# A change to a kernel

A Trainium2 kernel in Tile for eight cores. Each change is traced through the code before it is run; then its result is given, and at the end why.

## The inputs

From the reference program:

~~~python
kernel_name = 'mk_flamingo_gated_d1_seqx_r8_5dbd93'
~~~

The reference program's inputs, by name, type and shape, before any split over the cores:

~~~text
x: bfloat16 [8, 128, 256]
ctx_2048: bfloat16 [8, 128, 256]
g_xattn: bfloat16 [1]
g_ffn: bfloat16 [1]
L0_xattn_ssm_kernel: bfloat16 [16, 256]
L0_xattn_D: bfloat16 [16]
L0_ffn_w_norm: bfloat16 [256]
L0_ffn_w_router: bfloat16 [256, 32]
L0_ffn_w_gate: bfloat16 [32, 256, 176]
L0_ffn_w_up: bfloat16 [32, 256, 176]
L0_ffn_w_down: bfloat16 [32, 176, 256]
L0_ffn_sw_gate: bfloat16 [256, 704]
L0_ffn_sw_up: bfloat16 [256, 704]
L0_ffn_sw_down: bfloat16 [704, 256]
L0_ffn_w_shared_gate: bfloat16 [256, 1]
~~~

## The kernel

This version passes the check below.

~~~python
import numpy as np
import ml_dtypes
import concourse.bass as bass
from concourse import mybir
from concourse.libnrt import (
    PhysicalAddress,
    get_dma_mask_from_physical,
    logical_to_physical_core_id,
)
ACT = mybir.ActivationFunctionType
ALU = mybir.AluOpType
BF = mybir.dt.bfloat16
F32 = mybir.dt.float32
ALL8 = ("core_a", "core_b", "hbm")
NCORE = 8
P = 128
FR = mybir.dt.float32r
POOL = mybir.EngineType.Pool
SP = mybir.EngineType.SP
ACTE = mybir.EngineType.Activation
GROUP4 = ("core_b", "hbm")
def input_shard_spec():
    return {
        "x": (None, ALL8, None),
        "ctx_2048": (None, ALL8, None),
        "L0_xattn_ssm_kernel": (ALL8, None),
        "L0_xattn_D": (ALL8,),
        "L0_ffn_w_gate": (GROUP4, None, None),
        "L0_ffn_w_up": (GROUP4, None, None),
        "L0_ffn_w_down": (GROUP4, None, None),
    }
def _order_tables():
    b = np.arange(P) // 16
    r = np.arange(P) % 16
    before_b = b[:, None] < b[None, :]
    same_b = b[:, None] == b[None, :]
    before_r = r[:, None] < r[None, :]
    t = np.stack([before_b | (same_b & before_r), before_b | same_b, before_b], axis=1)
    return t.astype(np.float32).astype(ml_dtypes.bfloat16)
def kernel(tc, ins, outs):
    nc = tc.nc
    order_t = nc.inline_tensor(_order_tables(), name="order_tab")
    with (
        tc.sbuf_pool(name="sb", bufs=1) as sb,
        tc.psum_pool(name="ps", bufs=1) as ps,
        tc.tile_pool(name="dr", bufs=1, space=bass.MemoryType.DRAM) as dr,
    ):
        _body(tc, nc, ins, outs[0], sb, ps, order_t, dr)
def _arms(tc, engines):
    for arm in tc.SwitchCoreId(engines, n=128):
        chip = arm.logical - arm.logical % NCORE
        yield arm, arm.logical % NCORE, chip
def _to(arm, chip, rank):
    dst = logical_to_physical_core_id(chip + rank, arm.node_id_4)
    pa = PhysicalAddress.from_phys(dst)
    return pa, get_dma_mask_from_physical(arm.pa.phys, dst)
def _body(tc, nc, ins, out, sb, ps, order_t, dr):
    def S(shape, dt, name):
        return sb.tile(shape, dt, name=name)
    def bank(shape, dt=F32):
        return ps.tile(shape, dt, tag="bank", bufs=6, name="bank")
    def acc(shape, dt=F32):
        return ps.tile(shape, dt, tag="acc", bufs=2, name="acc")
    xin = S([P, 3, 2, P], BF, "xin")
    gm_all = S([P, NCORE, 64], BF, "gm_all")
    part_in = S([P, 3, 256], BF, "part_in")
    fin_dr = dr.tile([8, P, 256], BF, name="fin_dr")
    with tc.collective(
        replica_groups=[list(range(NCORE))],
        shared_outs=[xin[:], gm_all[:], part_in[:], fin_dr[:]],
        sems=6,
    ) as cc, tc.manual_schedule():
        _compute(tc, nc, ins, out, S, bank, acc, order_t, cc, xin, gm_all, part_in, fin_dr)
def _compute(tc, nc, ins, out, S, bank, acc, order_t, cc, xin, gm_all, part_in, fin_dr):
    s_x, s_g, s_f, s_f1, *s_p = cc.sems
    ksb = S([1, 2, P], BF, "ksb")
    d_sb = S([1, 2], BF, "d_sb")
    kpad = S([1, 256, 2], F32, "kpad")
    ctx_sb = S([P, 256], BF, "ctx_sb")
    x_sb = S([P, 256], BF, "x_sb")
    ta_bf = S([P, 2, P], BF, "ta_bf")
    ta = S([P, 2, P], FR, "ta")
    tb = S([P, P, 2], F32, "tb")
    ident = S([P, P], BF, "ident")
    ident32 = S([P, P], F32, "ident32")
    flip = S([P, P], BF, "flip")
    mhalf = S([P, 1], F32, "mhalf")
    warm = S([P, 512], BF, "warm")
    gts = S([P, 2], BF, "gts")
    tg = S([P, 2], F32, "tg")
    wn = S([P, 2], BF, "wn")
    wn32 = S([P, 2], F32, "wn32")
    wr = S([P, 2, 32], BF, "wr")
    wsg = S([P, 2, 1], BF, "wsg")
    rw = S([P, 2, 34], FR, "rw")
    order_sb = S([P, 3, P], BF, "order_sb")
    swg = S([P, 2, 704], BF, "swg")
    swu = S([P, 2, 704], BF, "swu")
    swd = S([P, 6, 256], BF, "swd")
    wg = S([P, 2, 8 * 176], BF, "wg")
    wu = S([P, 2, 8 * 176], BF, "wu")
    wd = S([P, 11, 256], BF, "wd")
    xT = S([P, 2, P], BF, "xT")
    xTr = S([P, 2, P], FR, "xTr")
    gm = S([P, 64], BF, "gm")
    part_out = S([P, 3, 256], BF, "part_out")
    fin = S([P, 256], BF, "fin")
    ksrc = ins["L0_xattn_ssm_kernel"]
    nc.sync.dma_start(out=ksb[:], in_=ksrc[:, 0:P].rearrange("(o h) l -> o h l", o=1))
    nc.scalar.dma_start(out=d_sb[:], in_=ins["L0_xattn_D"][:].rearrange("(o h) -> o h", o=1))
    nc.sync.dma_start(out=x_sb[:], in_=ins["x"][:, :, :].rearrange("b r l -> (b r) l"))
    nc.scalar.dma_start(out=ctx_sb[:], in_=ins["ctx_2048"][:, :, :].rearrange("b r l -> (b r) l"))
    wsrc = [
        (w[:].rearrange("p k (e f) -> p k e f", f=176)[:, k], ins[n][:, :, :].rearrange("e (p k) f -> p k e f", k=2)[:, k])
        for w, n in ((wg, "L0_ffn_w_gate"), (wu, "L0_ffn_w_up"))
        for k in range(2)
    ]
    k_ap = ksrc[:, :]
    nc.sync.dma_start(
        out=ta_bf[:], in_=bass.AP(k_ap.tensor, k_ap.offset + 1, [[1, P], [256, 2], [1, P]])
    )
    nc.sync.dma_start(out=wsrc[0][0][:, 0:4], in_=wsrc[0][1][:, 0:4])
    dum = S([1, 2], F32, "dum")
    nc.vector.memset(warm[:], 0.0)
    nc.vector.memset(dum[:], 0.0)
    nc.scalar.activation(dum[:, 0:1], dum[:, 1:2], ACT.Silu)
    nc.vector.memset(kpad[:, 0:P], 0.0)
    pid = nc.vector.partition_id()
    e0 = 8 * (pid % 4)
    nc.gpsimd.memset(ident32[:], 0.0)
    nc.gpsimd.affine_select(
        out=ident32[:], in_=ident32[:], compare_op=ALU.not_equal, fill=1.0, base=0,
        pattern=[[-1, P]], channel_multiplier=1,
    )
    nc.gpsimd.tensor_copy(ident[:], ident32[:])
    nc.gpsimd.memset(flip[:], 0.0)
    nc.gpsimd.affine_select(
        out=flip[:], in_=flip[:], compare_op=ALU.not_equal, fill=1.0, base=1 - P,
        pattern=[[1, P]], channel_multiplier=1,
    )
    nc.gpsimd.memset(mhalf[:], -0.5)
    def warm_up(n):
        wp = bank([P, 512])
        for _ in range(n):
            nc.tensor.matmul(wp[:], lhsT=warm[:, 0:P], rhs=warm[:], start=True, stop=True)
    def rsqrt(v, eps, nm):
        r = S([P, 1], F32, nm + "r")
        if eps is None:
            nc.gpsimd.tensor_tensor(r[:], v, mhalf[:], ALU.pow)
            return r
        t = S([P, 1], F32, nm + "t")
        nc.vector.tensor_scalar(t[:], v, eps, None, ALU.add)
        nc.gpsimd.tensor_tensor(r[:], t[:], mhalf[:], ALU.pow)
        return r
    nc.vector.tensor_copy(kpad[:, P:256].rearrange("o l h -> o h l"), ksb[:])
    nc.vector.tensor_add(kpad[:, P], ksb[:, :, 0], d_sb[:])
    w_at = []
    for d in range(4):
        reg = nc.vector.alloc_register(f"core{d}")
        if d:
            nc.vector.reg_alu(reg, pid, d, ALU.bitwise_xor)
        else:
            nc.vector.reg_mov(reg, pid)
        at = []
        for mul, add, top_val in ((8, 0, 56), (64, e0, 472)):
            r = nc.vector.alloc_register(f"at{d}_{mul}")
            nc.vector.reg_mul(r, reg, mul)
            if mul == 64:
                nc.vector.reg_add(r, r, add)
            at.append(nc.vector.snap(r, donate=True, min_val=0, max_val=top_val))
        w_at.append(at)
    p_ap = kpad[:]
    nc.sync.dma_start(
        out=tb[:].rearrange("m l h -> m (l h)"), in_=bass.AP(p_ap.tensor, p_ap.offset + 2 * P, [list(p_ap.ap[0]), [-2, P], [1, 2 * P]])
    )
    for i, n in enumerate(("g_xattn", "g_ffn")):
        nc.sync.dma_start(out=gts[:, i : i + 1], in_=ins[n][:].partition_broadcast(P))
    nc.sync.dma_start(out=wsrc[0][0][:, 4:8], in_=wsrc[0][1][:, 4:8])
    nc.sync.dma_start(out=wsrc[1][0], in_=wsrc[1][1])
    nc.sync.dma_start(out=wn[:], in_=ins["L0_ffn_w_norm"][:].rearrange("(p k) -> p k", k=2))
    nc.sync.dma_start(out=wr[:], in_=ins["L0_ffn_w_router"][:, :].rearrange("(p k) e -> p k e", k=2))
    nc.sync.dma_start(out=wsg[:], in_=ins["L0_ffn_w_shared_gate"][:, :].rearrange("(p k) e -> p k e", k=2))
    nc.sync.dma_start(out=wsrc[2][0], in_=wsrc[2][1])
    nc.sync.dma_start(out=wsrc[3][0], in_=wsrc[3][1])
    nc.sync.dma_start(out=order_sb[:], in_=order_t[:, :, :])
    mvq = S([P, 2], F32, "mvq")
    stq = S([P, 6], F32, "stq")
    nc.vector.bn_stats(stq[:], x_sb[:])
    nc.vector.bn_aggr(mvq[:], stq[:])
    rq = rsqrt(mvq[:, 1:2], 1e-5, "q")
    q_sb = S([P, 256], FR, "q_sb")
    nc.vector.tensor_scalar(q_sb[:], x_sb[:], mvq[:, 0:1], None, ALU.subtract)
    warm_up(7)
    kT = S([P, 2, P], BF, "kT")
    ktp = bank([P, 2, P], BF)
    for mc in range(2):
        nc.tensor.transpose(ktp[:, mc], ctx_sb[:, mc * P : (mc + 1) * P], ident[:])
    tap = bank([P, 2, P])
    nc.tensor.matmul(tap[:], lhsT=flip[:], rhs=ta_bf[:], start=True, stop=True)
    nc.vector.tensor_copy(kT[:], ktp[:])
    nc.scalar.copy(ta[:], tap[:])
    diagq = S([P, P], FR, "diagq")
    nc.scalar.activation(diagq[:], ident32[:], ACT.Copy, scale=rq[:])
    warm_up(3)
    kv = S([P, 2, 2, 512], FR, "kv")
    def products(eng, mc, h):
        kk = kT[:, mc].rearrange("p (b h i) -> p h b i", b=8, h=2)[:, h]
        eng.tensor_tensor(
            kv[:, mc, h].rearrange("p (b i j) -> p b i j", b=8, i=8),
            kk.unsqueeze(3).broadcast_to([P, 8, 8, 8]),
            kk.unsqueeze(2).broadcast_to([P, 8, 8, 8]),
            ALU.mult,
        )
    products(nc.vector, 0, 0)
    products(nc.gpsimd, 1, 0)
    products(nc.vector, 0, 1)
    products(nc.gpsimd, 1, 1)
    qtp = bank([P, 2, P])
    for lc in range(2):
        nc.tensor.matmul(qtp[:, lc], lhsT=q_sb[:, lc * P : (lc + 1) * P], rhs=diagq[:], start=True, stop=True)
    qT = S([P, 2, P], F32, "qT")
    nc.scalar.copy(qT[:], qtp[:])
    tbr = tb[:].bitcast(FR)
    z = S([P, 2, 8, P], FR, "z")
    identg = S([P, P], FR, "identg")
    xa = [acc([P, P]), acc([P, P])]
    cut = {(0, 0): (0, 8), (0, 1): (0, 4, 8), (1, 0): (0, 8), (1, 1): (0, 6, 8)}
    yps = {k: [bank([P, 8, j - i, 8]) for i, j in zip(c, c[1:])] for k, c in cut.items()}
    def conv(lc, h, mc):
        w = ta[:, h] if lc > mc else tbr[:, :, h]
        c = cut[lc, h]
        for y, i, j in reversed(list(zip(yps[lc, h], c, c[1:]))):
            rhs = kv[:, mc, h].rearrange("p (b ij) -> p b ij", b=8)[:, :, 8 * i : 8 * j]
            nc.tensor.matmul(y[:], lhsT=w, rhs=rhs, start=(mc == 0), stop=(mc == lc))
    def times_q(eng, lc, h, i0, i1):
        c = cut[lc, h]
        n = max(n for n in range(len(c) - 1) if c[n] <= i0)
        y = yps[lc, h][n][:, :, i0 - c[n] : i1 - c[n]]
        if eng is nc.gpsimd:
            y_sb = S([P, 8, i1 - i0, 8], F32, f"y{lc}{h}{i0}")
            nc.scalar.copy(y_sb[:], y)
            y = y_sb[:]
        eng.tensor_mul(
            z[:, lc].rearrange("p i (b h j) -> p h b i j", b=8, h=2)[:, h, :, i0:i1],
            y,
            qT[:, lc].rearrange("p (b h i) -> p h b i", b=8, h=2)[:, h, :, i0:i1]
            .unsqueeze(3).broadcast_to([P, 8, i1 - i0, 8]),
        )
    x1 = S([P, 2, P], F32, "x1")
    st1 = S([P, 2, 6], F32, "st1")
    mv1 = S([P, 2], F32, "mv1")
    def sum_i(lc, i0, i1):
        for i in range(i0, i1):
            nc.tensor.matmul(xa[lc][:], lhsT=z[:, lc, i], rhs=identg[:], start=False, stop=(i == 7))
    conv(0, 0, 0)
    conv(1, 0, 0)
    conv(0, 1, 0)
    conv(1, 0, 1)
    for lc in range(2):
        nc.tensor.matmul(
            xa[lc][:], lhsT=ident[:], rhs=x_sb[:, lc * P : (lc + 1) * P], start=True, stop=False
        )
    nc.scalar.activation(tg[:], gts[:], ACT.Tanh)
    nc.scalar.activation(identg[:], ident32[:], ACT.Copy, scale=tg[:, 0:1])
    times_q(nc.vector, 0, 0, 0, 4)
    times_q(nc.vector, 0, 1, 0, 4)
    times_q(nc.vector, 0, 0, 4, 8)
    times_q(nc.gpsimd, 0, 1, 4, 8)
    conv(1, 1, 0)
    conv(1, 1, 1)
    times_q(nc.gpsimd, 1, 1, 6, 8)
    sum_i(0, 0, 8)
    nc.gpsimd.tensor_copy(wn32[:], wn[:])
    nc.gpsimd.tensor_copy(rw[:, :, 0:32], wr[:])
    nc.gpsimd.tensor_copy(rw[:, :, 32:33], wsg[:])
    nc.gpsimd.tensor_copy(rw[:, :, 33:34], wsg[:])
    times_q(nc.vector, 1, 0, 0, 4)
    times_q(nc.vector, 1, 1, 0, 4)
    times_q(nc.vector, 1, 0, 4, 8)
    times_q(nc.vector, 1, 1, 4, 6)
    sum_i(1, 0, 8)
    nc.vector.bn_stats(st1[:, 0], xa[0][:])
    eps1 = 1e-11 / (1.0 + 1e-6)
    nc.vector.tensor_scalar(st1[:, 0, 2:3], st1[:, 0, 2:3], 256.0 * eps1, None, ALU.add)
    nc.scalar.copy(x1[:, 0], xa[0][:])
    nc.vector.bn_stats(st1[:, 1], xa[1][:])
    nc.vector.bn_aggr(mv1[:], st1[:])
    rs = rsqrt(mv1[:, 1:2], None, "s")
    x1f = x1[:].rearrange("p a l -> p (a l)")
    xc = S([P, 256], FR, "xc")
    diag = S([P, P], FR, "diag")
    for lc in range(2):
        nc.vector.tensor_scalar(xc[:, lc * P : (lc + 1) * P], xa[lc][:], mv1[:, 0:1], None, ALU.subtract)
    nc.scalar.copy(x1[:, 1], xa[1][:])
    nc.vector.tensor_scalar(diag[:], ident32[:], rs[:], (1.0 + 1e-6) ** -0.5, ALU.mult, ALU.mult)
    warm_up(6)
    for k in range(2):
        xnp = bank([P, P])
        nc.tensor.matmul(xnp[:], lhsT=xc[:, k::2], rhs=diag[:], start=True, stop=True)
        if k == 0:
            nc.scalar.activation(xT[:, k], xnp[:], ACT.Copy, scale=wn32[:, k : k + 1])
            xnp0 = xnp
        else:
            nc.vector.tensor_scalar(xT[:, k], xnp[:], wn32[:, k : k + 1], None, ALU.mult)
            nc.vector.tensor_scalar(xTr[:, 0], xnp0[:], wn32[:, 0:1], None, ALU.mult)
            nc.scalar.activation(xTr[:, k], xnp[:], ACT.Copy, scale=wn32[:, k : k + 1])
    for arm, me, chip in _arms(tc, [POOL]):
        for d in (1, 2, 3):
            pa, mask = _to(arm, chip, me ^ d)
            cc.remote_dma(
                xin[:, d - 1], xT[:], remote_sem=s_x, pid=pa.pnc, routing_id=pa.rid, dma_engine_mask=mask
            )
    cc.wait_inc(s_x, 48, acquire=[xin[:]])
    r1 = rsqrt(mv1[:, 1:2], 1e-5 - eps1, "r1")
    r1t = S([P, 1], F32, "r1t")
    nc.gpsimd.tensor_mul(r1t[:], r1[:], tg[:, 1:2])
    base = S([P, 256], F32, "base")
    nc.gpsimd.tensor_scalar(base[:], x1f, mv1[:, 0:1], r1t[:], ALU.subtract, ALU.mult)
    nc.gpsimd.tensor_add(base[:], base[:], x1f)
    h_own = S([P, 11, P], BF, "h_own")
    hs_own = S([P, 11, P], BF, "hs_own")
    hs = S([P, 11, 384], BF, "hs")
    h1 = S([P, 11, 384], BF, "h1")
    hw_own = S([P, 11, P], BF, "hw_own")
    hw = S([P, 11, 384], BF, "hw")
    wbc = S([P, 4, P], BF, "wbc")
    def own_mm(w, s0, s1):
        dst = bank([P, s1 - s0, P])
        for s in range(s0, s1):
            for k in range(2):
                nc.tensor.matmul(
                    dst[:, s - s0], lhsT=w[:, k, s::11], rhs=xT[:, k], start=(k == 0), stop=(k == 1)
                )
        return dst
    cuts = ((0, 4), (4, 8), (8, 11))
    own_g = [own_mm(wg, 0, 4)]
    lg = acc([P, 34])
    for k in range(2):
        nc.tensor.matmul(lg[:], lhsT=xTr[:, k], rhs=rw[:, k], start=(k == 0), stop=(k == 1))
    own_g += [own_mm(wg, *c) for c in cuts[1:]]
    own_u = [own_mm(wu, *c) for c in cuts]
    top = S([P, 8], F32, "top")
    nc.vector.max(top[:], lg[:, 0:32])
    nq = S([P, 1], F32, "nq")
    nc.vector.tensor_scalar(nq[:], top[:, 0:1], -0.25, None, ALU.mult)
    th = S([P, 32], F32, "th")
    nc.scalar.activation(th[:], lg[:, 0:32], ACT.Tanh, bias=nq[:], scale=0.25)
    ths = S([P, 1], F32, "ths")
    nc.scalar.activation(ths[:], lg[:, 32:33], ACT.Tanh, scale=0.5)
    nc.scalar.activation(hs_own[:, 0:4], own_g[0][:], ACT.Silu)
    nc.vector.tensor_scalar(gm[:, 32:64], lg[:, 0:32], top[:, 3:4], None, ALU.is_ge)
    den = S([P, 32], F32, "den")
    nc.vector.tensor_scalar(den[:], th[:], -1.0, 1.0, ALU.mult, ALU.add)
    nc.vector.reciprocal(den[:], den[:])
    rt = S([P, 32], F32, "rt")
    nc.vector.scalar_tensor_tensor(rt[:], th[:], 1.0, den[:], ALU.add, ALU.mult)
    ex = S([P, 32], F32, "ex")
    zs = S([P, 1], F32, "zs")
    nc.scalar.activation(ex[:], rt[:], ACT.Square, accum_out=zs[:])
    for (s0, s1), gp in zip(cuts[1:], own_g[1:]):
        nc.scalar.activation(hs_own[:, s0:s1], gp[:], ACT.Silu)
    nc.vector.tensor_mul(h_own[:, 0:4], own_u[0][:], hs_own[:, 0:4])
    rz = S([P, 1], F32, "rz")
    nc.vector.reciprocal(rz[:], zs[:])
    nc.vector.scalar_tensor_tensor(gm[:, 0:32], ex[:], rz[:], gm[:, 32:64], ALU.mult, ALU.mult)
    sg_tg = S([P, 1], F32, "sg_tg")
    i_g = cc.remote_dma_broadcast_einops(gm_all[:], gm[:], remote_sem=s_g, repeat="R p f -> S p R f")
    cc.wait_inc(s_g, i_g, acquire=[gm_all[:]])
    for (s0, s1), up in zip(cuts[1:], own_u[1:]):
        nc.vector.tensor_mul(h_own[:, s0:s1], up[:], hs_own[:, s0:s1])
    def gate_up(s, between=None):
        gp = bank([P, 3, P])
        for k in range(2):
            nc.tensor.matmul(gp[:], lhsT=wg[:, k, s::11], rhs=xin[:, :, k], start=(k == 0), stop=(k == 1))
        if between:
            between()
        up = bank([P, 3, P])
        for k in range(2):
            nc.tensor.matmul(up[:], lhsT=wu[:, k, s::11], rhs=xin[:, :, k], start=(k == 0), stop=(k == 1))
        nc.scalar.activation(hs[:, s], gp[:].rearrange("p a t -> p (a t)"), ACT.Silu)
        return up
    def times_up(s, up):
        nc.vector.tensor_mul(h1[:, s], up[:].rearrange("p a t -> p (a t)"), hs[:, s])
    def weigh(s, eng):
        eng.tensor_mul(hw[:, s], h1[:, s], wbc[:, 1:4].rearrange("p a t -> p (a t)"))
    for s in range(2):
        times_up(s, gate_up(s))
    mine = S([P, 8, 8], BF, "mine")
    nc.vector.tensor_copy(mine[:], gm_all[:, :, 32:64][:, :, bass.ds(e0, 8)])
    nc.gpsimd.memset(swd[0:64, 5, :], 0.0)
    nc.gpsimd.tensor_scalar(sg_tg[:], ths[:], 0.5, 0.5, ALU.mult, ALU.add)
    nc.gpsimd.tensor_mul(sg_tg[:], sg_tg[:], tg[:, 1:2])
    nc.gpsimd.tensor_copy(swg[0:1, 0, 0:1], mine[0:1, 0, 0:1])
    nc.sync.dma_start(out=swg[:], in_=ins["L0_ffn_sw_gate"][:, :].rearrange("(p k) f -> p k f", k=2))
    nc.sync.dma_start(out=swu[:], in_=ins["L0_ffn_sw_up"][:, :].rearrange("(p k) f -> p k f", k=2))
    nc.sync.dma_start(
        out=wd[:],
        in_=ins["L0_ffn_w_down"][:, :, :].rearrange("e f c -> (e f) c").rearrange("(n s) c -> n s c", s=11),
    )
    sd = ins["L0_ffn_sw_down"]
    nc.sync.dma_start(out=swd[:, 0:5, :], in_=sd[0:640, :].rearrange("(s p) c -> p s c", p=P))
    nc.sync.dma_start(out=swd[64:128, 5, :], in_=sd[640:704, :])
    times_up(2, gate_up(2))
    pos = acc([P, 8, 8])
    def positions():
        mms = [(0, slice(0, 8), None)]
        mms += [(1, slice(c + 1, 8), c) for c in range(7)]
        mms += [(2, slice(0, c), c) for c in range(1, 8)]
        for n, (t, cols, c) in enumerate(mms):
            rhs = mine[:] if c is None else mine[:, c : c + 1].broadcast_to([P, cols.stop - cols.start, 8])
            nc.tensor.matmul(
                pos[:, cols], lhsT=order_sb[:, t], rhs=rhs, start=(n == 0), stop=(n == len(mms) - 1)
            )
    up3 = gate_up(3, positions)
    w_exp = S([P, 4, 8, 16], BF, "w_exp")
    gmf = gm_all[:].rearrange("p c e -> p (c e)")
    posf = pos[:].rearrange("p c e -> p (c e)")
    for d, (p_at, g_at) in enumerate(w_at):
        nc.vector.scalar_tensor_tensor(
            w_exp[:, d],
            posf[:, bass.ds(p_at, 8)].unsqueeze(2).broadcast_to([P, 8, 16]),
            128.0,
            gmf[:, bass.ds(g_at, 8)].unsqueeze(2).broadcast_to([P, 8, 16]),
            ALU.is_lt,
            ALU.mult,
        )
    times_up(3, up3)
    up4 = gate_up(4)
    wbp = acc([P, 4, P])
    for d in range(4):
        nc.tensor.matmul(
            wbp[:, d], lhsT=w_exp[:, d].rearrange("p e f -> p (e f)"), rhs=ident[:], start=True, stop=True
        )
    nc.scalar.copy(wbc[:], wbp[:])
    times_up(4, up4)
    for s in range(5, 11):
        times_up(s, gate_up(s))
        if s == 5:
            for i in range(6):
                weigh(i, nc.gpsimd)
        if s >= 7:
            weigh(s - 1, nc.vector)
    weigh(10, nc.vector)
    sh = S([P, 6, P], BF, "sh")
    shg = S([P, 6, P], BF, "shg")
    def shared(c0, c1):
        gp = bank([P, c1 - c0, P])
        up = bank([P, c1 - c0, P])
        for w, dst in ((swg, gp), (swu, up)):
            for c in range(c0, c1):
                f0 = min(128 * c, 576)
                for k in range(2):
                    nc.tensor.matmul(
                        dst[:, c - c0], lhsT=w[:, k, f0 : f0 + P], rhs=xT[:, k], start=(k == 0), stop=(k == 1)
                    )
        nc.scalar.activation(shg[:, c0:c1], gp[:], ACT.Silu)
        nc.vector.tensor_mul(sh[:, c0:c1], up[:], shg[:, c0:c1])
    for d in (1, 2, 3):
        ap = acc([P, 256])
        for n, s in enumerate((0, 1, 2, 6, 3, 7, 8, 4, 9, 5, 10)):
            nc.tensor.matmul(
                ap[:], lhsT=hw[:, s, (d - 1) * P : d * P], rhs=wd[:, s], start=(n == 0), stop=(n == 10)
            )
        nc.scalar.activation(part_out[:, d - 1], ap[:], ACT.Copy, scale=tg[:, 1:2])
        for arm, me, chip in _arms(tc, [POOL]):
            pa, mask = _to(arm, chip, me ^ d)
            cc.remote_dma(
                part_in[:, d - 1], part_out[:, d - 1], remote_sem=s_p[d // 3],
                pid=pa.pnc, routing_id=pa.rid, dma_engine_mask=mask,
            )
    cc.wait_inc(s_p[0], 32, acquire=[part_in[:, 0:2]])
    cc.wait_inc(s_p[1], 16, acquire=[part_in[:, 2]])
    nc.vector.tensor_mul(hw_own[:], h_own[:], wbc[:, 0:1].broadcast_to([P, 11, P]))
    shared(0, 4)
    shared(4, 6)
    acco = acc([P, 256])
    for s in range(11):
        nc.tensor.matmul(acco[:], lhsT=hw_own[:, s], rhs=wd[:, s], start=(s == 0), stop=(s == 10))
    for d in range(3):
        nc.gpsimd.tensor_add(base[:], base[:], part_in[:, d])
    nc.vector.scalar_tensor_tensor(base[:], acco[:], tg[:, 1:2], base[:], ALU.mult, ALU.add)
    shp = [bank([P, P]), bank([P, P])]
    for j, sp in enumerate(shp):
        cols = slice(j * P, j * P + P)
        for c in range(6):
            nc.tensor.matmul(sp[:], lhsT=sh[:, c], rhs=swd[:, c, cols], start=(c == 0), stop=(c == 5))
        nc.vector.scalar_tensor_tensor(fin[:, cols], sp[:], sg_tg[:], base[:, cols], ALU.mult, ALU.add)
    for arm, me, chip in _arms(tc, [POOL, SP, ACTE]):
        if me != 0:
            pa, mask = _to(arm, chip, 0)
            cc.remote_dma(
                fin_dr[:, 16 * me : 16 * me + 16, :], fin[:], remote_sem=(s_f, s_f1)[me // 4],
                pid=pa.pnc, routing_id=pa.rid, dma_engine_mask=mask,
            )
            continue
        nc.sync.dma_start(out=out[:, 0:16, :], in_=fin[:])
        for ranks, sem, eng in ((range(4, 8), s_f1, nc.sync), (range(1, 4), s_f, nc.scalar)):
            n = sum(
                get_dma_mask_from_physical(
                    logical_to_physical_core_id(chip + r, arm.node_id_4), arm.pa.phys
                ).bit_count()
                for r in ranks
            )
            rows = slice(16 * ranks[0], 16 * ranks[-1] + 16)
            cc.wait_inc(sem, n, acquire=[fin_dr[:, rows]])
            eng.dma_start(out=out[:, rows, :], in_=fin_dr[:, rows])
~~~

## The check

Each version is built for the chip and then run in the instruction-level simulator with its race detector on. The run must end, and the outputs must be finite and agree with the reference within bounds. A version can fail by a data race, a semaphore race, a deadlock, NaN or inf, wrong values, a read of memory that it has not written, or a refusal by the build. The simulator fills memory that was never written with NaN and refuses most reads of bytes that still belong to an earlier tile. Tile gives a tile its slot at its first write; tiles of one tag take their slots in the order in which the code first writes them, while other ready work may be reordered; a deadlock over slots is found when the kernel is built. The race detector takes semaphore waits and drains, with what follows from them, as order. Queue order serves between TensorE's matmuls and transposes, except in the row-tile case below; on another engine it does not order a compute instruction's write after an earlier compute instruction's read, whatever the distance. It also counts as data races, when nothing orders them, two engines on one PSUM bank and 32-partition quadrant, reads included; two matmuls from different row tiles of one tiling mode into one bank and quadrant; and two Pool instructions in which different Q7 cores both read or both write the same 16 partitions, the cores being counted from each operand's start partition. A wait on an engine's compute instruction covers its earlier compute instructions. Most reads of SBUF or PSUM bytes last written under another tensor's name are refused, padding included.

## Change 1, to the kernel above

~~~diff
--- before.py
+++ after.py
@@ -127,6 +127,21 @@
     nc.vector.memset(kpad[:, 0:P], 0.0)
     pid = nc.vector.partition_id()
     e0 = 8 * (pid % 4)
+    w_at = []
+    for d in range(4):
+        reg = nc.vector.alloc_register(f"core{d}")
+        if d:
+            nc.vector.reg_alu(reg, pid, d, ALU.bitwise_xor)
+        else:
+            nc.vector.reg_mov(reg, pid)
+        at = []
+        for mul, add, top_val in ((8, 0, 56), (64, e0, 472)):
+            r = nc.vector.alloc_register(f"at{d}_{mul}")
+            nc.vector.reg_mul(r, reg, mul)
+            if mul == 64:
+                nc.vector.reg_add(r, r, add)
+            at.append(nc.vector.snap(r, donate=True, min_val=0, max_val=top_val))
+        w_at.append(at)
     nc.gpsimd.memset(ident32[:], 0.0)
     nc.gpsimd.affine_select(
         out=ident32[:], in_=ident32[:], compare_op=ALU.not_equal, fill=1.0, base=0,
@@ -154,21 +169,6 @@
         return r
     nc.vector.tensor_copy(kpad[:, P:256].rearrange("o l h -> o h l"), ksb[:])
     nc.vector.tensor_add(kpad[:, P], ksb[:, :, 0], d_sb[:])
-    w_at = []
-    for d in range(4):
-        reg = nc.vector.alloc_register(f"core{d}")
-        if d:
-            nc.vector.reg_alu(reg, pid, d, ALU.bitwise_xor)
-        else:
-            nc.vector.reg_mov(reg, pid)
-        at = []
-        for mul, add, top_val in ((8, 0, 56), (64, e0, 472)):
-            r = nc.vector.alloc_register(f"at{d}_{mul}")
-            nc.vector.reg_mul(r, reg, mul)
-            if mul == 64:
-                nc.vector.reg_add(r, r, add)
-            at.append(nc.vector.snap(r, donate=True, min_val=0, max_val=top_val))
-        w_at.append(at)
     p_ap = kpad[:]
     nc.sync.dma_start(
         out=tb[:].rearrange("m l h -> m (l h)"), in_=bass.AP(p_ap.tensor, p_ap.offset + 2 * P, [list(p_ap.ap[0]), [-2, P], [1, 2 * P]])
@@ -198,9 +198,9 @@
     tap = bank([P, 2, P])
     nc.tensor.matmul(tap[:], lhsT=flip[:], rhs=ta_bf[:], start=True, stop=True)
     nc.vector.tensor_copy(kT[:], ktp[:])
-    nc.scalar.copy(ta[:], tap[:])
     diagq = S([P, P], FR, "diagq")
     nc.scalar.activation(diagq[:], ident32[:], ACT.Copy, scale=rq[:])
+    nc.scalar.copy(ta[:], tap[:])
     warm_up(3)
     kv = S([P, 2, 2, 512], FR, "kv")
     def products(eng, mc, h):
@@ -433,14 +433,15 @@
         )
     nc.scalar.copy(wbc[:], wbp[:])
     times_up(4, up4)
+    weigh(0, nc.vector)
+    for s in range(1, 5):
+        weigh(s, nc.gpsimd)
     for s in range(5, 11):
         times_up(s, gate_up(s))
-        if s == 5:
-            for i in range(6):
-                weigh(i, nc.gpsimd)
-        if s >= 7:
-            weigh(s - 1, nc.vector)
-    weigh(10, nc.vector)
+        for i in {6: (5,), 7: (6,), 8: (7,), 9: (9,), 10: (10,)}.get(s, ()):
+            weigh(i, nc.vector)
+        if s == 8:
+            weigh(8, nc.gpsimd)
     sh = S([P, 6, P], BF, "sh")
     shg = S([P, 6, P], BF, "shg")
     def shared(c0, c1):
@@ -457,7 +458,7 @@
         nc.vector.tensor_mul(sh[:, c0:c1], up[:], shg[:, c0:c1])
     for d in (1, 2, 3):
         ap = acc([P, 256])
-        for n, s in enumerate((0, 1, 2, 6, 3, 7, 8, 4, 9, 5, 10)):
+        for n, s in enumerate((0, 1, 2, 5, 6, 3, 7, 4, 9, 8, 10)):
             nc.tensor.matmul(
                 ap[:], lhsT=hw[:, s, (d - 1) * P : d * P], rhs=wd[:, s], start=(n == 0), stop=(n == 10)
             )
@@ -478,7 +479,9 @@
         nc.tensor.matmul(acco[:], lhsT=hw_own[:, s], rhs=wd[:, s], start=(s == 0), stop=(s == 10))
     for d in range(3):
         nc.gpsimd.tensor_add(base[:], base[:], part_in[:, d])
-    nc.vector.scalar_tensor_tensor(base[:], acco[:], tg[:, 1:2], base[:], ALU.mult, ALU.add)
+    for j in range(2):
+        cols = slice(j * P, j * P + P)
+        nc.vector.scalar_tensor_tensor(base[:, cols], acco[:, cols], tg[:, 1:2], base[:, cols], ALU.mult, ALU.add)
     shp = [bank([P, P]), bank([P, P])]
     for j, sp in enumerate(shp):
         cols = slice(j * P, j * P + P)
~~~

### Trace

1. The diff, in order.
 - Hunks 1 and 2: the `w_at` loop (`core{d}`, `at{d}_{mul}` registers, Vector) moves from behind the `kpad` adds to just behind `e0 = 8 * (pid % 4)`.
 - Hunk 3: on ScalarE, `diagq` is now written before `nc.scalar.copy(ta[:], tap[:])`. It touches `rq`, `ident32`, and tag `bank` through `tap`.
 - Hunk 4: the `weigh` calls change place and engine. They touch `hw`, `h1`, `wbc`.
 - Hunk 5: the order of s in the accumulation into `ap` (tag `acc`) changes.
 - Hunk 6: the add of `acco` into `base` is cut into two column halves of 128.

2. Registers. Does the moved loop read a value not yet made? It reads `pid` and `e0`, both assigned on the two lines directly above its new place.
 - For d=0, `reg_mov` gives pid; the first `at` is 8*pid, at most 56. The second is 64*pid + e0, at most 448 + 24 = 472, matching `top_val`.
 - For d=3 the register holds pid^3, still 0..7, so the bounds stay 56 and 472.
 - Each `r` is made by `reg_mul`, optionally `reg_add`, and then snapped. No later line rewrites it.
 - The crossed Vector lines are the `kpad` copy and add, neither of which allocates a register. Peak register demand therefore does not grow: all eight snapped values were already live until `w_exp`. The line `at.append(nc.vector.snap(...))` is unchanged.

3. Does the delayed Vector queue hold up something that it in turn waits for? The moved instructions wait on no tile. The `kpad` copy still follows `memset(kpad[:, 0:P])` and still precedes the `tb` DMA in the trace.

4. ScalarE order. `diagq` waits for `ident32` and `rq`.
 - `rq` comes from `bn_stats`, `bn_aggr` and `tensor_scalar` on Vector, then `pow` on Pool. Those come before `nc.vector.tensor_copy(kT[:], ktp[:])` on Vector, and need only `x_sb` and `mhalf`.
 - Nothing in that chain needs `ta`. A cycle would need Vector or Pool to wait on `ta` before producing `rq`, and `ta` is first read by `conv(1, 0, 0)`.

5. Bank slots around it. First writes of tag `bank` are: first warm-up tile, `ktp`, `tap`, second warm-up tile, `qtp`, then the six `yps` tiles in the order of the convs.
 - Six slots hold the first five and the `yps[0,0]` tile. The seventh takes the slot of the first warm-up tile, whose accessors are all TensorE matmuls.
 - A later one takes the slot of `tap`, released by the `ta` copy, which follows `diagq`. `diagq` needs no PSUM tile, so the release is only delayed.
 - `qtp` needs `diagq`, now issued earlier on ScalarE. No ring forms.

6. Does the new `weigh` schedule cover every s exactly once, after `times_up(s)`?
 - Before the loop: 0 on Vector, 1 to 4 on Pool; `times_up` 0..4 have been traced by then.
 - s=5: `.get(5, ())` is empty, so nothing.
 - s=6: weighs 5, written by `times_up(5)` one trip before.
 - s=8: weighs 7 on Vector and then 8 on Pool; `times_up(8)` stands above in that trip.
 - s=9: weighs 9, and s=10 weighs 10, each straight after its own `times_up`.
 - The set is 0,1,2,3,4,5,6,7,8,9,10. No column group of `hw` is left unwritten.

7. Operands of `weigh`. It reads `h1[:, s]` and `wbc[:, 1:4]`, both BF in SBUF with 384 elements, and writes `hw[:, s]`. Pool touches no PSUM. Both inputs start at partition 0, so the cross-quadrant Vector hazard does not arise.

8. Is `wbc` ready for `weigh(0, nc.vector)`? The line `nc.scalar.copy(wbc[:], wbp[:])` stands before it in the trace, so a read-after-write edge from ScalarE is tracked. That copy waits for four transposing matmuls, which wait for `w_exp`, Vector work earlier than `times_up(4)`. Vector thus waits on something whose inputs it has already produced.
 - While Vector waits, `up` tiles stay held and TensorE may stall in `gate_up(5)` onward. The matmuls into `wbp` were issued before those, so the stall ends.
 - `weigh(9)` and `weigh(10)` directly follow a Vector write of `h1[:, s]`. The Trainium skill's Vector page warns that the pipeline drain does not make a same-engine read-after-write safe. The tile access history covers the pair with a semaphore, since both are named `h1` tile accesses.

9. Can Vector and Pool race on `hw`? Pool writes groups 1..4 and 8, Vector writes 0, 5, 6, 7, 9, 10. These are disjoint bytes in each partition. Consecutive Pool operations all start at partition 0, so one Q7 core serves the same 16 partitions in each. They may contend for the shared SBUF port, which costs time only.

10. Accumulation order. `(0, 1, 2, 5, 6, 3, 7, 4, 9, 8, 10)` has 11 members, each of 0..10 once.
 - n=0 is s=0 with `start`, n=5 is s=3 with neither, and n=10 is s=10 with `stop`. `lhsT` and `rhs` use the same s, so the products pair correctly. Only fp32 summation order differs.
 - TensorE waits at s=8 for Pool's `weigh(8)`. Pool does that before its first remote send for d=1, and the send alone needs `part_out` from this group. Pool reaches it in queue order, so no ring.

11. `acc` slots: `lg`, `pos`, `wbp`, three `ap`, `acco` keep their order over two slots. The first `ap` takes the slot of `pos`, which `w_exp` has finished with; the second takes that of `wbp`, which the `wbc` copy releases. Neither release moved behind a new dependency.

12. Split `base` add. j=0 covers columns 0..127, j=1 covers 128..255, so together all 256. Each instruction has one PSUM tensor (`acco`) and one SBUF tensor (`base`), meeting the one-PSUM-input rule. Output and input halves coincide element by element.
 - Pool's three `tensor_add` on the full `base` precede in the trace, and both halves depend on the last of them.
 - TensorE may fill `shp` while Vector reads `acco`. Is that one bank? PSUM tiles are padded to a bank, and `shp` and `acco` are live tiles of separate tags, hence separate banks.
 - `fin[:, cols]` then reads `base[:, cols]`, written by the matching half. `cols` is a plain Python slice reassigned in the next loop, and `positions()` has its own local.

13. Remote traffic: `xin`, `gm_all`, `part_in` and `fin_dr` keep their sends, semaphores and waits (48 on `s_x`, 32 and 16 on `s_p`). No wait was removed by any hunk.

14. Weighing: every suspicion closed. The riskiest new access is `weigh(0, nc.vector)` reading `wbc` early, closed by `nc.scalar.copy(wbc[:], wbp[:])` before it with its inputs already issued. Next is the Pool write of `hw[:, 8]`, closed by its place ahead of the sends. The forecast is that the version passes.

Verdict before the run: it passes the check (chance of passing: 93 in 100).

### Result

The version passed the check.

## Why change 1 passed

A near version read memory that it had not written, or went out of bounds:

~~~text
concourse.bass_interp.WorkerFailure: Worker process crashed during simulation: 1 (exit code 1), 2 (exit code 1), 3 (exit code 1), 4 (exit code 1), 5 (exit code 1), 6 (exit code 1), 7 (exit code 1), 8 (exit code 1)
Worker 1 raised RuntimeError: Attempt to read data for sbuf tensor h1_738 (id: 68) accessed memory that's uninitialized
(The other workers' errors are in this exception's `raised`, and on stderr.)
~~~

From that version to this one:

~~~diff
--- before.py
+++ after.py
@@ -435,5 +435,5 @@
     times_up(4, up4)
     weigh(0, nc.vector)
-    for s in (1, 2, 3, 4, 8):
+    for s in range(1, 5):
         weigh(s, nc.gpsimd)
     for s in range(5, 11):
@@ -441,4 +441,6 @@
         for i in {6: (5,), 7: (6,), 8: (7,), 9: (9,), 10: (10,)}.get(s, ()):
             weigh(i, nc.vector)
+        if s == 8:
+            weigh(8, nc.gpsimd)
     sh = S([P, 6, P], BF, "sh")
     shg = S([P, 6, P], BF, "shg")
~~~

The place most easily broken is the read of `h1[:, 8]` by `weigh(8, nc.gpsimd)`. Its only writer is `times_up(8, gate_up(8))`, traced in the trip s = 8 of `for s in range(5, 11)`. Here `if s == 8:` puts the Pool multiply after that write in the same trip, so the tracked access to `h1` makes Pool wait for Vector's product.

The near version had `for s in (1, 2, 3, 4, 8):` ahead of the loop. At that point only groups 0 to 4 of `h1` were written, so group 8 was read with no earlier writer to depend on. Its message, "Attempt to read data for sbuf tensor h1_738 ... uninitialized", names that tensor; group 8 is the only one read early. Dependencies follow the order in which the code issues accesses, so a later write cannot make an earlier read wait. This rule comes from the code and the message together.

The remaining groups hold too: 5, 6, 7, 9 and 10 are weighed on Vector at trips 6 to 10, each after its `times_up`. All eleven `hw` groups are written once before the `ap` matmuls, whose new order also names each group once.

The trace in hindsight. The forecast was right. Step 6 decided it, placing `times_up(8)` above the Pool `weigh(8)`. Step 8's "four transposing matmuls" are `nc.tensor.matmul` calls with `rhs=ident[:]`, which give the transpose of each `w_exp[:, d]`. Step 11 holds: "the first `ap` takes the slot of `pos`" and "the second takes that of `wbp`". The `acc` tiles run `xa[0]`, `xa[1]`, `lg`, `pos`, `wbp`, three `ap`, `acco`; over two slots in rotation, `wbp` takes the slot of `lg`, so the first `ap` does take that of `pos`, and the second that of `wbp`. Its list only leaves out the two `xa` tiles, which does not change these pairs. The result settles the register and slot-ring doubts of steps 2, 5 and 10 for the simulator; the chip was not run.

To carry over. When per-group work is moved ahead of or into the loop that produces the groups, list for each index the line that writes it and check that this line is issued before the read.
